# A change to a kernel

A Trainium2 kernel in raw Bass. Each change is traced through the code before it is run; then its result is given, and at the end why.

## The inputs

From the reference program:

~~~python
kernel_name = 'mk_xattn_ffn_d2_seqx_r8_d4d31c'
~~~

The reference program's inputs, by name, type and shape:

~~~text
x: float32 [16, 128, 128]
ctx_1024: float32 [16, 128, 128]
L0_xattn_Wq: float32 [128, 8]
L0_xattn_bq: float32 [8]
L0_xattn_Wout: float32 [128, 128]
L0_xattn_bout: float32 [128]
L0_ffn_fc1_A: float32 [32, 128, 64]
L0_ffn_fc1_B: float32 [32, 64, 512]
L0_ffn_fc2_A: float32 [32, 512, 64]
L0_ffn_fc2_B: float32 [32, 64, 128]
L0_ffn_fc1_logits: float32 [32]
L0_ffn_fc2_logits: float32 [32]
L1_xattn_Wq: float32 [128, 128]
L1_xattn_bq: float32 [128]
L1_xattn_Wk: float32 [128, 128]
L1_xattn_bk: float32 [128]
L1_xattn_Wv: float32 [128, 128]
L1_xattn_bv: float32 [128]
L1_xattn_Wo: float32 [128, 128]
L1_xattn_bo: float32 [128]
L1_ffn_w_r1: float32 [128, 32]
L1_ffn_b_r1: float32 [32]
L1_ffn_w_r2: float32 [32, 8]
L1_ffn_b_r2: float32 [8]
L1_ffn_w_h1: float32 [128, 32]
L1_ffn_b_h1: float32 [32]
L1_ffn_w_h2: float32 [32, 1]
L1_ffn_b_h2: float32 [1]
L1_ffn_expert_w1: float32 [8, 256, 64]
L1_ffn_expert_b1: float32 [8, 64]
L1_ffn_expert_w2: float32 [8, 64, 384]
L1_ffn_expert_b2: float32 [8, 384]
L1_ffn_w_s1: float32 [256, 64]
L1_ffn_b_s1: float32 [64]
L1_ffn_w_s2: float32 [64, 384]
L1_ffn_b_s2: float32 [384]
L1_ffn_shared_weight: float32 []
L1_ffn_w_f1: float32 [128, 256]
L1_ffn_b_f1: float32 [256]
L1_ffn_w_f2: float32 [256, 128]
L1_ffn_b_f2: float32 [128]
L1_ffn_integration_weight: float32 [128]
L1_ffn_mu: float32 [128]
~~~

## The kernel

This version passes the check below. Parts that the changes do not touch are left out, as marked.

~~~python
import numpy as np
import concourse.bass as bass
from concourse import mybir
from contextlib import ExitStack
B, S, D = 16, 128, 128
T = B * S
CH = 512
NCH = T // CH
BPC = CH // S
DH, HEADS = 8, 16
NF = S // 2 + 1
TOPK = int(2 * np.log(256))
PRIM, RANK, FF = 32, 64, 512
KC = PRIM * RANK // 128
FT = FF // 128
E, H, HT = 8, 64, 4
# ... lines 17 to 26 stand in the diff
          ("ew2", 128, HT * 3 * D), ("eb2", 96, 3 * D), ("ws1", 128, 2 * H), ("bs1", H, 1),
          ("ws2", H, 3 * D), ("bs2", 96, 3 * D), ("wf1", 128, 2 * D), ("bf1", 128, 2),
          ("wf2", 128, 2 * D), ("bf2", 128, 1), ("iw", 128, 1), ("mu", 128, 1),
          ("sw", 128, 1), ("sel", E, HT * 128), ("iota", 128, E)]
def columns(layout):
    at, out = 0, {}
    for name, rows, cols in layout:
# ... lines 34 to 36 left out
def build(nc, d_xtok, d_xT, d_ctxT, d_packA, d_packB, d_a1, d_b1, d_a2, d_b2, d_out):
    F, BF, U32 = mybir.dt.float32, mybir.dt.bfloat16, mybir.dt.uint32
    ALU, ACT, AX = mybir.AluOpType, mybir.ActivationFunctionType, mybir.AxisListType
    colA, nA = columns(PACK_A)
# ... lines 41 to 43 left out
    with ctx:
# ... lines 45 to 47 left out
        def sem(name):
            if name not in sems:
                sems[name] = ctx.enter_context(nc.semaphore(name))
            return sems[name]
        xtok_f = sb("xtok", [128, B * D])
        xtok = xtok_f[:, :].rearrange("p (b d) -> p b d", b=B)
        xT = sb("xT", [128, T])
        ctxT = sb("ctxT", [128, T])
        pA = sb("pA", [128, nA])
        pB = sb("pB", [128, nB])
        a1_f = sb("a1", [128, KC * D])
        b1_f = sb("b1", [128, KC * FF])
        a2_f = sb("a2", [128, KC * FF])
        b2_f = sb("b2", [128, KC * D])
        a1 = a1_f[:, :].rearrange("p (k d) -> p k d", k=KC)
        b1 = b1_f[:, :].rearrange("p (k d) -> p k d", k=KC)
        a2 = a2_f[:, :].rearrange("p (k d) -> p k d", k=KC)
        b2 = b2_f[:, :].rearrange("p (k d) -> p k d", k=KC)
        def A(name, a=0, b=None):
            r, at, n = colA[name]
            return pA[0:r, at + a:at + (n if b is None else b)]
        def W(name, a=0, b=None):
            r, at, n = colB[name]
            return pB[0:r, at + a:at + (n if b is None else b)]
        bank = [ctx.enter_context(nc.psum_tensor(f"bank{i}", [128, 512], F)) for i in range(8)]
        hB_f = sb("hB", [128, 2 * FT * CH])
        blk = hB_f[:, :].rearrange("p (n m) -> p n m", m=128)
        qt = hB_f[:, 0:384].rearrange("p (a b c) -> p a b c", a=3, b=B)
        qk = blk[:, 3:5, :]
# ... lines 77 to 95 left out
        kT = sb("kT", [128, T])
        vtok_f = sb("vtok", [128, B * D])
        vtok = vtok_f[:, :].rearrange("p (b d) -> p b d", b=B)
        w1 = sb("w1", [128, FF])
        w2 = sb("w2", [128, FT, D])
# ... lines 101 to 105 left out
        ztok = zz[:, 0:2 * CH].rearrange("p (a b d) -> p a b d", a=2, b=BPC)
# ... lines 107 to 119 left out
        xi = sb("xi", [128, T])
        r1 = sb("r1", [33, 2, CH])
        lg = sb("lg", [128, B, E])
        top = sb("top", [128, B, 8])
        tix = sb("tix", [128, B, 8], U32)
        tif = sb("tif", [128, B, 8])
        rt = sb("rt", [128, 5, B])
        swc = sb("swc", [128, 4])
        cf2 = sb("cf2", [128, 2, B])
        mrep = xtok_f[:, 0:B * 96].bitcast(BF).rearrange("p (a b m) -> p a b m", a=2, b=B)
        identb = sb("identb", [128, 128], BF)
# ... lines 131 to 137 stand in the diff
        brem = b2_f[0:96, 0:12 * D].rearrange("p (q i n) -> p q i n", q=2, i=2)
        iwh = sb("iwh", [128, 1])
        bh2h = sb("bh2h", [128, 1])
        vT = a1_f
        hid = a2_f[:, 0:HT * CH].rearrange("p (f n) -> p f n", f=HT)
        hs = kT[0:H, 3 * CH:4 * CH]
        hm = a2_f[:, HT * CH:3 * HT * CH].rearrange("p (a f n) -> p a f n", a=2, f=HT)
        ew = a2_f[:, 3 * HT * CH:4 * HT * CH].rearrange("p (f n) -> p f n", f=4)
        pw = xtok_f[:, 0:3 * CH].rearrange("p (f n) -> p f n", f=3)
# ... lines 147 to 151 left out
        fh = zz[:, 0:2 * CH].rearrange("p (f n) -> p f n", f=2)
        th = zz[:, 2 * CH:3 * CH]
        h1 = zz[0:32, 3 * CH:4 * CH]
        rr = ctxT[:, 3 * CH:4 * CH]
        res = xT
        def ck(c):
# ... lines 158 to 163 stand in the diff
        for t in range(-1, SLOTS):
# ... lines 165 to 178 stand in the diff
            sp.wait_ge(sem("out"), 16 * NCH)
        @block.gpsimd
        def _(pool):
# ... lines 182 to 185 left out
            pool.memset(r1[32:33, :, :], 1.0).then_inc(sem("r1one"), 1)
            pool.wait_ge(sem("r1one"), 1)
# ... lines 188 to 196 left out
            for s in range(STEPS):
                c = s % NCH
                pool.wait_ge(sem("e0"), s + 1)
# ... lines 200 to 213 stand in the diff
            act.wait_ge(sem("lgn"), 2)
            for i, n in enumerate(("log1", "log2")):
                act.activation(lg_e[:, i, :], A(n), ACT.Exp, bias=lg_n[:, i:i + 1],
                               accum_out=lg_n[:, 2 + i:3 + i]).then_inc(sem("lge"), 1)
# ... lines 218 to 241 stand in the diff
            def z_ffn(c):
                if c >= 2:
                    act.wait_ge(sem("fh_ps"), FT * (c - 1))
                ln_evac("ffn", c, zT[:, c % 2, :])
# ... lines 246 to 249 left out
            def gelus(c, tiles):
                for f in tiles:
                    act.wait_ge(sem("fh_ps"), FT * c + f + 1)
                    if c >= 2:
                        act.wait_ge(sem("fo_ps"), c - 1)
                    act.activation(hB[:, c % 2, f, :], bank[2 + f % 2][:, :], ACT.Gelu_apprx_tanh)\
                        .then_inc(sem("fh"), 1)
# ... lines 257 to 262 left out
            def exps(c):
# ... lines 264 to 266 left out
                for j in range(BPC):
                    act.activation(prob[:, c % 2, j, :], bank[7][:, j * S:(j + 1) * S], ACT.Exp,
                                   bias=nmax[:, c % 2, j:j + 1], accum_out=psum_[:, c % 2, j:j + 1])\
                        .then_inc(sem("prob"), 1)
            def o_evac(c):
                act.wait_ge(sem("o_ps"), c + 1)
                if c >= 2:
                    act.wait_ge(sem("x3_ps"), c - 1)
                act.activation(oT[:, c % 2, :], bank[7][:, :], ACT.Identity, bias=W("bv"))\
                    .then_inc(sem("o"), 1)
            def r1_gelu(c):
# ... lines 278 to 284 stand in the diff
                t = slice(c * BPC, (c + 1) * BPC)
                act.activation(rt[:, 1, t], rt[:, 0, t], ACT.Exp).then_inc(sem("de"), 1)
            def expand_evac(c, ba, bb):
                for k in range(2):
                    act.wait_ge(sem("m_ps"), 2 * c + k + 1)
                    act.activation(m72[:, k, ck(c)], bank[(ba, bb)[k]][0:96, :], ACT.Copy)\
                        .then_inc(sem("m72"), 1)
                for j in range(HT):
# ... lines 293 to 331 stand in the diff
                    if s >= 1:
                        act.wait_ge(sem("f2_ps"), s)
                    act.activation(fh[:, j, :], bank[6 + (j + 1) % 2][:, :], ACT.Gelu,
                                   bias=W("bf1", j, j + 1)).then_inc(sem("fhg"), 1)
# ... lines 336 to 338 left out
                act.activation(h1, bank[7][0:32, :], ACT.Gelu, bias=W("bh1")).then_inc(sem("h1"), 1)
# ... lines 340 to 345 left out
            for s in range(STEPS + 1):
                it2 = s >= NCH
                if s < STEPS:
                    for j in range(HT):
# ... lines 350 to 352 left out
                        act.activation(hid[:, j, :], bank[6 + j % 2][:, :], ACT.Gelu,
                                       bias=W("eb1", j, j + 1)).then_inc(sem("hid"), 1)
# ... lines 355 to 357 left out
                    act.activation(hs, bank[6][0:H, :], ACT.Gelu, bias=W("bs1")).then_inc(sem("hs"), 1)
# ... lines 359 to 367 left out
                        act.wait_ge(sem("sp"), 3 * (s - 1) + k + 1)
# ... lines 369 to 373 left out
                act.activation(ab[:, :, :], ab[:, :, :], ACT.Ln, bias=1.0).then_inc(sem("ln"), 1)
# ... lines 375 to 389 left out
        def _(dve):
# ... lines 391 to 393 left out
                ins.then_inc(sem("dve_chain"), 1)
                dve.wait_ge(sem("dve_chain"), chain[0])
            dve.wait_ge(sem("in_A"), 16)
# ... lines 397 to 402 stand in the diff
            for b in range(B):
                dve.wait_ge(sem("st"), b + 1)
                dve.bn_aggr(mv[:, b, :], st[:, b, :]).then_inc(sem("mv"), 1)
            dve.wait_ge(sem("mv"), B)
            dve.tensor_scalar(veps[:, :], mv[:, :, 1], EPS, None, ALU.add).then_inc(sem("veps"), 1)
            dve.wait_ge(sem("lge"), 2)
            link(dve.reciprocal(lg_n[:, 4:6], lg_n[:, 2:4]))
            for i in range(2):
                for half in range(2):
# ... lines 412 to 420 stand in the diff
            link(dve.tensor_tensor(qt[:, 0], colsum, mean, ALU.mult))
            link(dve.tensor_tensor(qt[:, 1], qps, qt[:, 0], ALU.subtract))
            dve.wait_ge(sem("rstd"), 1)
# ... lines 424 to 432 stand in the diff
            for n, (i, j) in enumerate(((0, 0), (1, 1), (0, 1), (1, 0))):
                last = dve.tensor_tensor_reduce(out=junk[:, n, :], in0=fr[:, i, 0, :], in1=fr[:, j, 1, :],
                                                scale=1.0, scalar=0.0, op0=ALU.mult, op1=ALU.add,
                                                accum_out=red[:, n:n + 1])
                last.then_inc(sem("spec"), 1)
            dve.wait_ge(sem("spec"), 4)
            dve.tensor_scalar(red[:, 4:5], red[:, 0:1], red[:, 1:2], A("a1"), ALU.add, ALU.mult)\
                .then_inc(sem("spec"), 1)
            dve.tensor_scalar(red[:, 5:6], red[:, 3:4], red[:, 2:3], A("a1"), ALU.subtract, ALU.mult)\
# ... lines 442 to 448 left out
            dve.wait_ge(sem("in_a1"), 16)
            dve.tensor_tensor(a1[:, :, :], a1[:, :, :], wcol[:, 0, :].unsqueeze(2).to_broadcast([128, KC, D]),
                              ALU.mult).then_inc(sem("a1s"), 1)
# ... lines 452 to 454 left out
            dve.tensor_scalar(red[:, 6:7], m8[:, 0, 0:1], -1.0, None, ALU.mult).then_inc(sem("negmax"), 1)
# ... lines 456 to 471 left out
            link(dve.tensor_scalar(red[:, 0:2], red[:, 9:11], red[:, 8:9], A("a2"), ALU.mult, ALU.mult))
            wc, ws = red[:, 0:1], red[:, 1:2]
            vc, vs = fr[:, 0, 1, :], fr[:, 1, 1, :]
            dve.tensor_scalar(ab_f[:, 0, :], vs, ws, None, ALU.mult).then_inc(sem("spc"), 1)
            dve.tensor_scalar(ab_f[:, 1, :], vc, ws, None, ALU.mult).then_inc(sem("spc"), 1)
            dve.wait_ge(sem("spc"), 2)
            dve.scalar_tensor_tensor(ab_f[:, 2, :], vc, wc, ab_f[:, 0, :], ALU.mult, ALU.add)\
                .then_inc(sem("abf"), 1)
            dve.scalar_tensor_tensor(ab_f[:, 3, :], vs, wc, ab_f[:, 1, :], ALU.mult, ALU.subtract)\
                .then_inc(sem("abf"), 1)
            dve.wait_ge(sem("in_b2"), 16)
            dve.tensor_tensor(b2[:, :, :], b2[:, :, :], wcol[:, 1, :].unsqueeze(2).to_broadcast([128, KC, D]),
# ... lines 484 to 490 stand in the diff
                    .unsqueeze(2).to_broadcast([128, BPC, HEADS, DH])
# ... lines 492 to 498 stand in the diff
                for j in range(BPC):
                    dve.wait_ge(sem("lst"), BPC * n + j + 1)
                    dve.bn_aggr(lmv[:, n % 2, j, :], lst[:, n % 2, j, :]).then_inc(sem("lmv"), 1)
                dve.wait_ge(sem("lmv"), BPC * (n + 1))
                dve.tensor_scalar(lve[:, n % 2, :], lmv[:, n % 2, :, 1], EPS, None, ALU.add)\
# ... lines 504 to 510 stand in the diff
                for j in range(BPC):
                    dve.tensor_scalar(ztok[:, n % 2, j, :], t[:, j * D:(j + 1) * D], lmv[:, n % 2, j, 0:1],
                                      lrs[:, n % 2, j:j + 1], ALU.subtract, ALU.mult)\
                        .then_inc(sem("ztok"), 1)
            def ffn_add(c):
                dve.wait_ge(sem("fo_ps"), c + 1)
                dve.tensor_tensor(xT[:, ck(c)], bank[4][:, :], xT[:, ck(c)], ALU.add)\
                    .then_inc(sem("x2"), 1)
# ... lines 519 to 530 left out
            def att_pt(c):
                dve.wait_ge(sem("pt_ps"), c + 1)
                if c >= 2:
                    dve.wait_ge(sem("o_ps"), c - 1)
                dve.tensor_copy(pT[:, c % 2], bank[5][:, :].rearrange("p (b k) -> p b k", b=BPC))\
                    .then_inc(sem("pT"), 1)
            def att_add(c):
                dve.wait_ge(sem("x3_ps"), c + 1)
                dve.scalar_tensor_tensor(xT[:, ck(c)], bank[5][:, :], W("bo"), xT[:, ck(c)],
                                         ALU.add, ALU.add).then_inc(sem("x3"), 1)
# ... lines 541 to 547 stand in the diff
                    dve.max(top[:, b, :], lg[:, b, :]).then_inc(sem("top"), 1)
                for b in range(c * BPC, (c + 1) * BPC):
                    dve.wait_ge(sem("top"), b + 1)
                    dve.max_index(tix[:, b, :], top[:, b, :], lg[:, b, :]).then_inc(sem("tix"), 1)
                dve.tensor_tensor(rt[:, 0, t], top[:, t, 1], top[:, t, 0], ALU.subtract).then_inc(sem("dl"), 1)
# ... lines 553 to 562 left out
            def weigh(c):
                t = slice(c * BPC, (c + 1) * BPC)
                dve.wait_ge(sem("de"), c + 1)
                link(dve.tensor_scalar(rt[:, 2, t], rt[:, 1, t], 1.0, None, ALU.add))
                link(dve.reciprocal(rt[:, 3, t], rt[:, 2, t]))
                link(dve.tensor_tensor(rt[:, 4, t], rt[:, 1, t], rt[:, 3, t], ALU.mult))
                for k in range(2):
                    dve.tensor_scalar(cf2[:, k, t], rt[:, 3 + k, t], swc[:, 3:4], None, ALU.mult)\
                        .then_inc(sem("cf2"), 1)
# ... lines 572 to 578 stand in the diff
            ln_stats("ffn", 0)
            ln_scale("ffn", 0)
            dve.wait_ge(sem("in_B"), 16)
            dve.tensor_scalar(bqs[:, :], W("bq"), SCALE, None, ALU.mult).then_inc(sem("bqs"), 1)
            dve.tensor_scalar(iwh[:, :], W("iw"), 0.5, None, ALU.mult).then_inc(sem("consts"), 1)
            dve.tensor_scalar(bh2h[:, :], W("bh2"), 0.5, None, ALU.mult).then_inc(sem("consts"), 1)
            dve.tensor_copy(identb[:, :], ident).then_inc(sem("identb"), 1)
            dve.tensor_copy(selb[:, :], W("sel")).then_inc(sem("selb"), 1)
# ... lines 587 to 590 left out
            def bias_parts():
                for i, n in enumerate(("eb2", "bs2")):
                    link(dve.tensor_copy(bhi[:, 0, i, :], W(n)))
                    link(dve.tensor_tensor(brem[:, 0, i, :], W(n), bhi[:, 0, i, :], ALU.subtract))
                    link(dve.tensor_copy(bhi[:, 1, i, :], brem[:, 0, i, :]))
                    link(dve.tensor_tensor(brem[:, 1, i, :], brem[:, 0, i, :], bhi[:, 1, i, :], ALU.subtract))
                    link(dve.tensor_copy(bhi[:, 2, i, :], brem[:, 1, i, :]))
                    for q in range(3):
# ... lines 599 to 636 stand in the diff
                dve.wait_ge(sem("f2_ps"), s + 1)
                dve.tensor_scalar(rr, bank[6][:, :], W("bf2"), iwh[:, 0:1], ALU.add, ALU.mult)\
                    .then_inc(sem("rr"), 1)
# ... lines 640 to 644 left out
                dve.tensor_tensor(xi[:, ck(c)], xi[:, ck(c)], rr, ALU.add).then_inc(sem("xi"), 1)
                if s >= NCH:
                    dve.wait_ge(sem("xi"), s + 1)
                    dve.tensor_tensor(res[:, ck(c)], xi[:, ck(c)], xT[:, ck(c)], ALU.add)\
                        .then_inc(sem("res"), 1)
            for s in range(STEPS):
# ... lines 651 to 655 left out
                if s >= 1:
                    dve.wait_ge(sem("ew"), 2 * s)
                dve.tensor_scalar(ew[:, 0, :], xi[:, ck(c)], W("mu"), None, ALU.subtract).then_inc(sem("e0"), 1)
# ... lines 659 to 662 left out
                dve.tensor_scalar(ew[:, 1, :], ew[:, 0, :], swc[:, 2:3], None, ALU.mult).then_inc(sem("e1"), 1)
                if s < NCH:
                    dve.wait_ge(sem("me0"), HT * (c + 1))
                    dve.wait_ge(sem("me1"), HT * (c + 1))
# ... lines 667 to 678 left out
                                             ALU.max, ALU.add).then_inc(sem("sp"), 1)
                dve.wait_ge(sem("e1"), s + 1)
                dve.wait_ge(sem("ew"), 2 * s + 2)
                for k in range(3):
                    dve.wait_ge(sem("sp"), 3 * s + k + 1)
# ... lines 684 to 686 left out
                if it2:
                    q = s - NCH
                    dve.wait_ge(sem("pw0"), q + 1)
                    dve.wait_ge(sem("pw"), 2 * q + 2)
                    for k in range(3):
# ... lines 692 to 695 left out
                        dve.scalar_tensor_tensor(ta[:, k, :], ta[:, k, :], 0.5, sm[:, k, :],
                                                 ALU.mult, ALU.subtract).then_inc(sem("vv"), 1)
                        dve.wait_ge(sem("tg"), 3 * s + k + 1)
                        dve.wait_ge(sem("vv"), 3 * q + k + 1)
                        dve.scalar_tensor_tensor(tg[:, k, :], tg[:, k, :], 1.0, ta[:, k, :],
                                                 ALU.add, ALU.mult).then_inc(sem("y"), 1)
                else:
                    for k in range(3):
                        dve.wait_ge(sem("tg"), 3 * s + k + 1)
                        dve.scalar_tensor_tensor(tg[:, k, :], tg[:, k, :], 1.0, sm[:, k, :],
                                                 ALU.add, ALU.mult).then_inc(sem("y"), 1)
                    dve.wait_ge(sem("y"), 3 * s + 3)
                    link(dve.tensor_tensor(sm[:, 0, :], sm[:, 0, :], sm[:, 1, :], ALU.add))
                    dve.scalar_tensor_tensor(vT[:, ck(c)], sm[:, 0, :], -1.0, sm[:, 2, :],
                                             ALU.mult, ALU.subtract).then_inc(sem("v1"), 1)
# ... lines 711 to 715 left out
                dve.scalar_tensor_tensor(xn, tg[:, 0, :], 0.05 if it2 else -0.05, xi[:, ck(c)],
                                         ALU.mult, ALU.add).then_inc(sem("xn"), 1)
            refine(STEPS - 1)
        @block.tensor
        def _(pe):
            def mm(out, lhsT, rhs, start=True, stop=True):
                return pe.matmul(out, lhsT, rhs, start=start, stop=stop)
            pe.wait_ge(sem("ones"), 1)
            pe.wait_ge(sem("in_A"), 16)
# ... lines 725 to 779 stand in the diff
                n = LN[which, c]
                pe.wait_ge(sem("ztok"), BPC * (n + 1))
                if n == 0:
                    pe.wait_ge(sem("w1"), 1)
                else:
                    pe.wait_ge(sem("z"), n)
                for j in range(BPC):
                    last = pe.transpose(bank[6][:, j * 128:(j + 1) * 128], ztok[:, n % 2, j, :], ident)
                last.then_inc(sem("zt_ps"), 1)
            def ffn_up(c, tiles):
                pe.wait_ge(sem("z"), LN["ffn", c] + 1)
                for f in tiles:
                    n = FT * c + f
                    if n >= 2:
                        pe.wait_ge(sem("fh"), n - 1)
                    mm(bank[2 + f % 2][:, :], w1[:, f * 128:(f + 1) * 128], zT[:, c % 2, :])\
                        .then_inc(sem("fh_ps"), 1)
# ... lines 797 to 802 stand in the diff
                              start=f == 0, stop=f == FT - 1)
                last.then_inc(sem("fo_ps"), 1)
            def q_proj(c):
                pe.wait_ge(sem("z"), LN["att", c] + 1)
                if c >= 1:
                    pe.wait_ge(sem("x3"), c)
                mm(bank[5][:, :], W("wq"), z3[:, :]).then_inc(sem("q_ps"), 1)
            def scores(c):
# ... lines 811 to 813 left out
                for j in range(BPC):
                    b = c * BPC + j
                    last = mm(bank[7][:, j * S:(j + 1) * S], qT[:, c % 2, j * S:(j + 1) * S],
                              kT[:, b * S:(b + 1) * S])
                last.then_inc(sem("s_ps"), 1)
            def probs_t(c):
                pe.wait_ge(sem("pn"), c + 1)
                for j in range(BPC):
                    last = pe.transpose(bank[5][:, j * S:(j + 1) * S], pn[:, c % 2, j, :], ident)
                last.then_inc(sem("pt_ps"), 1)
            def att_v(c):
                pe.wait_ge(sem("pT"), c + 1)
                for j in range(BPC):
                    b = c * BPC + j
                    last = mm(bank[7][:, j * S:(j + 1) * S], vtok[:, b, :], pT[:, c % 2, j, :])
                last.then_inc(sem("o_ps"), 1)
            def att_out(c):
                pe.wait_ge(sem("o"), c + 1)
# ... lines 832 to 844 stand in the diff
                for k in range(2):
                    for j in range(BPC):
                        last = mm(bank[(ba, bb)[k]][0:96, j * 128:(j + 1) * 128], mrep[:, k, c * BPC + j, :],
                                  identb[:, :])
                    last.then_inc(sem("m_ps"), 1)
                pe.wait_ge(sem("cf2"), 2 * (c + 1))
                for k in range(2):
                    pe.wait_ge(sem("m72"), 2 * c + k + 1)
                    for j in range(BPC):
                        t = c * BPC + j
                        last = pe.transpose(bank[(ba, bb)[k]][:, j * 128:(j + 1) * 128],
                                            cf2[:, k, t:t + 1].to_broadcast([128, 128]), ident)
                    last.then_inc(sem("c_ps"), 1)
                for j in range(HT):
                    for k in range(2):
                        if j == 0:
                            pe.wait_ge(sem("cb"), 2 * c + k + 1)
                        else:
                            pe.wait_ge(sem(f"me{k}"), HT * c + j)
# ... lines 864 to 923 stand in the diff
            pe.wait_ge(sem("x2"), NCH)
            pe.wait_ge(sem("bparts"), 6)
            def expert_out(s, k, part, out, last_of=None):
                c = s % NCH
                cols = slice(part * D, (part + 1) * D)
                src = m72[:, k - 1, ck(c)] if k else onesb[:, :]
# ... lines 930 to 932 left out
                for j in range(HT):
                    last = mm(out, W("ew2", j * 3 * D + part * D, j * 3 * D + (part + 1) * D),
                              hm[:, k - 1, j, :], start=False, stop=j == HT - 1)
                return last
            def refine_a(s):
                pe.wait_ge(sem("xn"), s + 1)
                for j in range(2):
                    pe.wait_ge(sem("hid"), HT * min(s + 2, STEPS))
# ... lines 941 to 945 left out
                mm(bank[7][0:32, :], W("wh1"), xn).then_inc(sem("h1_ps"), 1)
            def refine_b(s):
                pe.wait_ge(sem("fhg"), 2 * s + 2)
                for j in range(2):
                    last = mm(bank[6][:, :], W("wf2", j * 128, (j + 1) * 128), fh[:, j, :],
# ... lines 951 to 954 left out
            for s in range(STEPS):
                c, it2 = s % NCH, s >= NCH
                if it2:
                    pe.wait_ge(sem("xi"), s - NCH + 1)
                    pe.wait_ge(sem("v1"), s - NCH + 1)
                for j in range(HT + 1):
# ... lines 961 to 972 left out
                    last = mm(out, W(name, o, o + M), xi[:, ck(c)], stop=not it2)
                    if it2:
                        last = mm(out, W(name, wd + o, wd + o + M), vT[:, ck(c)], start=False)
# ... lines 976 to 982 left out
                    pe.wait_ge(sem("me0"), 3 * HT)
                    pe.wait_ge(sem("me1"), 3 * HT)
# ... lines 985 to 987 left out
                        pe.wait_ge(sem("sp"), 3 * (s - 1) + k + 1)
# ... lines 989 to 1014 left out
def kernel(**inputs):
# ... lines 1016 to 1038 left out
    parts.update(
        wq8=g["L0_xattn_Wq"], bq8=rep(g["L0_xattn_bq"]), log1=rep(g["L0_ffn_fc1_logits"]),
        log2=rep(g["L0_ffn_fc2_logits"]), wout=g["L0_xattn_Wout"], bout=col(g["L0_xattn_bout"]),
        wq=g["L1_xattn_Wq"], wk=g["L1_xattn_Wk"], wv=g["L1_xattn_Wv"], wo=g["L1_xattn_Wo"],
        bq=col(g["L1_xattn_bq"]), bk=col(g["L1_xattn_bk"]), bv=col(g["L1_xattn_bv"]), bo=col(g["L1_xattn_bo"]),
        wr1=x("w_r1"), br1=col(x("b_r1"), 32), wr2=np.concatenate([x("w_r2"), x("b_r2")[None]], 0),
# ... lines 1045 to 1056 left out
        for name, (rows, a, cols) in at.items():
# ... lines 1058 to 1080 left out
~~~

## The check

Each version is built for the chip and then run in the instruction-level simulator with its race detector on. The run must end, and the outputs must be finite and agree with the reference within bounds. A version can fail by a data race, a semaphore race, a deadlock, NaN or inf, wrong values, a read of memory that it has not written, or a refusal by the build. The simulator fills memory that was never written with NaN and refuses most reads of bytes that still belong to an earlier tile.

## Change 1, to the kernel above

~~~diff
--- before.py
+++ after.py
@@ -17,10 +17,13 @@
 ITER = 2
 EPS = 1e-5
 NEG = -3.0e38
-PACK_A = [("wq8", 128, DH), ("bq8", 128, DH), ("log1", 128, PRIM), ("log2", 128, PRIM),
+PACK_A = [("wv", 128, D), ("wq8", 128, DH), ("bq8", 128, DH), ("log1", 128, PRIM), ("log2", 128, PRIM),
           ("wout", 128, D), ("cl", 128, NF), ("sl", 128, NF), ("cf", NF, S), ("sf", NF, S),
           ("a1", NF, 1), ("a2", NF, 1), ("bout", 128, 1), ("ident", 128, 128),
-          ("bk", 128, 1), ("wk", 128, D), ("wv", 128, D)]
+          ("bk", 128, 1), ("wk", 128, D)]
+VK = D + DH
+VB = CH // VK
+VG = -(-B // VB)
 PACK_B = [("wq", 128, D), ("wo", 128, D), ("bq", 128, 1), ("bv", 128, 1), ("bo", 128, 1),
           ("wr1", 128, 32), ("br1", 32, 1), ("wr2", 33, E), ("wh1", 128, 32), ("bh1", 32, 1),
           ("wh2", 32, 1), ("bh2", 128, 1), ("ew1", 128, 2 * E * H), ("eb1", 128, HT),
@@ -131,7 +134,7 @@
         selb = sb("selb", [E, HT * 128], BF)
         m72 = sb("m72", [96, 2, T], BF)
         mexp = b1_f[:, :].bitcast(BF).rearrange("p (a f n) -> p a f n", a=2, f=HT)
-        cb = hB_f[:, :].rearrange("p (a n) -> p a n", a=2)
+        cb = hB_f[:, :].rearrange("p (c a n) -> p c a n", c=NCH, a=2)
         onesb = sb("onesb", [96, CH], BF)
         bparts = sb("bparts", [96, 2, 3 * D], BF)
         bhi = a1_f[0:96, 0:9 * D].bitcast(BF).rearrange("p (q i n) -> p q i n", q=3, i=2)
@@ -158,6 +161,8 @@
             return slice(c * CH, (c + 1) * CH)
         ident = A("ident")
         block = ctx.enter_context(nc.Block())
+        def vk_bank(g):
+            return bank[2 + g % 2][:, 0:VB * VK].rearrange("p (b n) -> p b n", b=VB)
         STEPS = ITER * NCH
         SLOTS = NCH + 2
         LN = {}
@@ -165,14 +170,20 @@
             for which, c in (("att", t - 1), ("rt", t - 2), ("ffn", t + 1)):
                 if 0 <= c < NCH:
                     LN[which, c] = len(LN)
+        half = KC // 2
         @block.sync
         def _(sp):
-            for dst, src, name in ((pA[:, :], d_packA, "in_A"), (xtok[:, :, :], d_xtok, "in_xtok"),
-                                   (xT[:, :], d_xT, "in_x"), (ctxT[:, :], d_ctxT, "in_ctx"),
-                                   (a1[:, :, :], d_a1, "in_a1"), (b1[:, :, :], d_b1, "in_b1"),
-                                   (b2[:, :, :], d_b2, "in_b2"), (a2[:, :, :], d_a2, "in_a2"),
-                                   (pB[:, :], d_packB, "in_B")):
+            for dst, src, name in ((pA[:, :], d_packA, "in_A"), (ctxT[:, :], d_ctxT, "in_ctx"),
+                                   (xtok[:, :, :], d_xtok, "in_xtok"), (xT[:, :], d_xT, "in_x"),
+                                   (a1[:, :, :], d_a1, "in_a1"),
+                                   (b1[:, 0:half, :], d_b1[:, 0:half, :], "in_b1_0"),
+                                   (b1[:, half:KC, :], d_b1[:, half:KC, :], "in_b1_1"),
+                                   (b2[:, :, :], d_b2, "in_b2")):
                 sp.dma_start(dst, src).then_inc(sem(name), 16)
+            for f in range(FT):
+                cols = slice(f * 128, (f + 1) * 128)
+                sp.dma_start(a2[:, :, cols], d_a2[:, :, cols]).then_inc(sem(f"in_a2_{f}"), 16)
+            sp.dma_start(pB[:, :], d_packB).then_inc(sem("in_B"), 16)
             for c in range(NCH):
                 sp.wait_ge(sem("res"), c + 1)
                 sp.dma_start(d_out[:, ck(c)], res[:, ck(c)]).then_inc(sem("out"), 16)
@@ -200,14 +211,14 @@
                 if s >= 1:
                     pool.wait_ge(sem("w"), 3 * s)
                 for k in range(2):
-                    pool.tensor_tensor(ew[:, 2 + k, :], ew[:, 0, :], cb[:, k, ck(c)], ALU.mult)\
+                    pool.tensor_tensor(ew[:, 2 + k, :], ew[:, 0, :], cb[:, c, k, :], ALU.mult)\
                         .then_inc(sem("ew"), 1)
                 if s >= NCH:
                     pool.wait_ge(sem("v1"), c + 1)
                     if s > NCH:
                         pool.wait_ge(sem("u"), 3 * (s - NCH))
                     for k in range(2):
-                        pool.tensor_tensor(pw[:, 1 + k, :], vT[:, ck(c)], cb[:, k, ck(c)], ALU.mult)\
+                        pool.tensor_tensor(pw[:, 1 + k, :], vT[:, ck(c)], cb[:, c, k, :], ALU.mult)\
                             .then_inc(sem("pw"), 1)
         @block.scalar
         def _(act):
@@ -218,24 +229,21 @@
             act.wait_ge(sem("cw_ps"), 1)
             act.activation(cw[:, :, :], bank[1][0:NF, 0:2 * D].rearrange("p (a d) -> p a d", a=2),
                            ACT.Copy).then_inc(sem("cw"), 1)
+            for g in range(VG):
+                b0, nb = g * VB, min(VB, B - g * VB)
+                act.wait_ge(sem("v_ps"), g + 1)
+                act.activation(vtok[:, b0:b0 + nb, :], vk_bank(g)[:, 0:nb, 0:D], ACT.Copy)\
+                    .then_inc(sem("v"), 1)
             for c in range(NCH):
                 act.wait_ge(sem("k_ps"), c + 1)
-                act.activation(kT[:, ck(c)], bank[2 + c % 2][:, :], ACT.Identity, bias=A("bk"))\
+                act.activation(kT[:, ck(c)], bank[6 + c % 2][:, :], ACT.Identity, bias=A("bk"))\
                     .then_inc(sem("k"), 1)
-            for c in range(NCH):
-                act.wait_ge(sem("v_ps"), c + 1)
-                act.activation(vtok[:, c * BPC:(c + 1) * BPC, :],
-                               bank[2 + c % 2][:, :].rearrange("p (a d) -> p a d", a=BPC), ACT.Copy)\
-                    .then_inc(sem("v"), 1)
             act.wait_ge(sem("negmax"), 1)
             act.activation(ecor[:, 0, :], cor[:, 0, :], ACT.Exp, bias=red[:, 6:7]).then_inc(sem("ecor"), 1)
             act.wait_ge(sem("w1_ps"), 1)
             act.activation(w1[:, :], bank[6][:, :], ACT.Copy).then_inc(sem("w1"), 1)
             act.wait_ge(sem("y_ps"), 1)
             act.activation(yb[:, :], bank[4][:, 0:128], ACT.Identity, bias=A("bout")).then_inc(sem("yb"), 1)
-            act.wait_ge(sem("w2_ps"), 1)
-            act.activation(w2[:, :, :], bank[7][:, :].rearrange("p (a d) -> p a d", a=FT), ACT.Copy)\
-                .then_inc(sem("w2"), 1)
             def ln_evac(which, c, dst):
                 act.wait_ge(sem("zt_ps"), LN[which, c] + 1)
                 act.activation(dst, bank[6][:, :], ACT.Copy).then_inc(sem("z"), 1)
@@ -278,7 +286,7 @@
                 act.wait_ge(sem("r1_ps"), c + 1)
                 if c >= 2:
                     act.wait_ge(sem("lg_ps"), c - 1)
-                act.activation(r1[0:32, c % 2, :], bank[1][0:32, :], ACT.Gelu, bias=W("br1"))\
+                act.activation(r1[0:32, c % 2, :], bank[4][0:32, :], ACT.Gelu, bias=W("br1"))\
                     .then_inc(sem("r1"), 1)
             def second_exp(c):
                 act.wait_ge(sem("dl"), c + 1)
@@ -293,39 +301,41 @@
                     act.wait_ge(sem("me_ps0"), HT * c + j + 1)
                     act.activation(mexp[:, 0, j, ck(c)], bank[ba][:, :], ACT.Copy).then_inc(sem("me0"), 1)
             z_ffn(0)
+            gelus(0, (0, 1))
+            act.wait_ge(sem("w2_ps"), 1)
+            act.activation(w2[:, :, :], bank[7][:, :].rearrange("p (a d) -> p a d", a=FT), ACT.Copy)\
+                .then_inc(sem("w2"), 1)
+            gelus(0, (2, 3))
             act.wait_ge(sem("bqs"), 1)
             act.activation(swc[:, 0:1], W("sw"), ACT.Exp, scale=-1.0).then_inc(sem("swe"), 1)
             for t in range(SLOTS):
-                f, a, q = t < NCH, 0 <= t - 1 < NCH, 0 <= t - 2 < NCH
-                if f:
+                f, a, q, x = (0 <= t - i < NCH for i in range(4))
+                if x and not f:
+                    second_exp(t - 3)
+                    expand_evac(t - 3, 2, 3)
+                if f and t:
                     gelus(t, (0, 1))
+                if q:
+                    o_evac(t - 2)
                 if a:
                     z_att(t - 1)
-                if f:
+                if f and t:
                     gelus(t, (2,))
                 if a:
                     q_evac(t - 1)
-                if f:
+                if f and t:
                     gelus(t, (3,))
-                if q:
-                    ln_evac("rt", t - 2, xi[:, ck(t - 2)])
-                if t == NCH:
-                    expand_evac(0, 2, 3)
                 if a:
                     exps(t - 1)
-                if t >= 3:
+                if x and f:
                     second_exp(t - 3)
-                if q:
+                    expand_evac(t - 3, 2, 3)
+                if q:
+                    ln_evac("rt", t - 2, xi[:, ck(t - 2)])
                     r1_gelu(t - 2)
                 if t + 1 < NCH:
                     z_ffn(t + 1)
-                if a:
-                    o_evac(t - 1)
-                if t == NCH:
-                    expand_evac(1, 2, 3)
-                if t == NCH + 1:
-                    expand_evac(2, 2, 3)
-                    second_exp(3)
+            second_exp(NCH - 1)
             def refine1(s):
                 for j in range(2):
                     act.wait_ge(sem("f1_ps"), 2 * s + j + 1)
@@ -397,6 +407,13 @@
             for i, n in enumerate(("log1", "log2")):
                 dve.tensor_reduce(lg_n[:, i:i + 1], A(n), AX.X, ALU.max, negate=True)\
                     .then_inc(sem("lgn"), 1)
+            for g in range(VG):
+                b0, nb = g * VB, min(VB, B - g * VB)
+                dve.wait_ge(sem("v_ps"), g + 1)
+                dve.tensor_tensor(qk[:, 1, b0 * DH:(b0 + nb) * DH].rearrange("p (b c) -> p b c", c=DH),
+                                  vk_bank(g)[:, 0:nb, D:VK],
+                                  A("bq8").unsqueeze(1).to_broadcast([128, nb, DH]), ALU.add)\
+                    .then_inc(sem("k8"), 1)
             dve.wait_ge(sem("in_xtok"), 16)
             for b in range(B):
                 dve.bn_stats(st[:, b, :], xtok[:, b, :]).then_inc(sem("st"), 1)
@@ -412,9 +429,8 @@
                     p = slice(64 * half, 64 * half + 64)
                     dve.tensor_scalar(wcol[p, i, :], lg_e[p, i, half:PRIM:2], lg_n[p, 4 + i:5 + i], None,
                                       ALU.mult).then_inc(sem("wcol"), 1)
-            dve.wait_ge(sem("qk_ps"), 1)
+            dve.wait_ge(sem("q8_ps"), 1)
             qps = bank[0][:, 0:128].rearrange("p (b c) -> p b c", c=DH)
-            kps = bank[0][:, 128:256].rearrange("p (b c) -> p b c", c=DH)
             colsum = bank[0][:, 256:264].unsqueeze(1).to_broadcast([128, B, DH])
             mean = mv[:, :, 0:1].to_broadcast([128, B, DH])
             bq_b = A("bq8").unsqueeze(1).to_broadcast([128, B, DH])
@@ -424,9 +440,7 @@
             link(dve.tensor_tensor(qt[:, 2], qt[:, 1], rstd[:, :].unsqueeze(2).to_broadcast([128, B, DH]),
                                    ALU.mult))
             dve.tensor_tensor(qk[:, 0, :].rearrange("p (b c) -> p b c", c=DH), qt[:, 2], bq_b, ALU.add)\
-                .then_inc(sem("qk"), 1)
-            dve.tensor_tensor(qk[:, 1, :].rearrange("p (b c) -> p b c", c=DH), kps, bq_b, ALU.add)\
-                .then_inc(sem("qk"), 1)
+                .then_inc(sem("q8"), 1)
             dve.wait_ge(sem("dft_ps"), 1)
             link(dve.tensor_copy(fr[:, :, :, :],
                                  bank[4][0:NF, :].rearrange("p (a b n) -> p a b n", a=2, b=2)))
@@ -484,7 +498,6 @@
                               ALU.mult).then_inc(sem("b2s"), 1)
             dve.wait_ge(sem("yb"), 1)
             dve.wait_ge(sem("in_x"), 16)
-            dve.wait_ge(sem("qk_ps"), 1)
             for c in range(NCH):
                 xv = xT[:, ck(c)].rearrange("p (b h c) -> p b h c", b=BPC, h=HEADS)
                 yv = yb[:, c * BPC * DH:(c + 1) * BPC * DH].rearrange("p (b c) -> p b c", b=BPC)\
@@ -492,7 +505,7 @@
                 dve.tensor_tensor(xv, xv, yv, ALU.add).then_inc(sem("x1"), 1)
             def ln_stats(which, c):
                 n = LN[which, c]
-                t = bank[0]
+                t = bank[n % 2]
                 dve.wait_ge(sem("tok_ps"), n + 1)
                 for j in range(BPC):
                     dve.bn_stats(lst[:, n % 2, j, :], t[:, j * D:(j + 1) * D]).then_inc(sem("lst"), 1)
@@ -504,7 +517,7 @@
                     .then_inc(sem("lve"), 1)
             def ln_scale(which, c):
                 n = LN[which, c]
-                t = bank[0]
+                t = bank[n % 2]
                 dve.wait_ge(sem("lrs"), n + 1)
                 if n >= 2:
                     dve.wait_ge(sem("zt_ps"), n - 1)
@@ -541,7 +554,7 @@
             def route(c):
                 t = slice(c * BPC, (c + 1) * BPC)
                 dve.wait_ge(sem("lg_ps"), c + 1)
-                dve.tensor_copy(lg[:, t, :], bank[1][:, 0:BPC * E].rearrange("p (b e) -> p b e", b=BPC))\
+                dve.tensor_copy(lg[:, t, :], bank[4][:, 0:BPC * E].rearrange("p (b e) -> p b e", b=BPC))\
                     .then_inc(sem("lg"), 1)
                 dve.wait_ge(sem("lg"), c + 1)
                 for b in range(c * BPC, (c + 1) * BPC):
@@ -572,7 +585,7 @@
             def expand_evac(c, ba, bb):
                 for k in range(2):
                     dve.wait_ge(sem("c_ps"), 2 * c + k + 1)
-                    dve.tensor_copy(cb[:, k, ck(c)], bank[(ba, bb)[k]][:, :]).then_inc(sem("cb"), 1)
+                    dve.tensor_copy(cb[:, c, k, :], bank[(ba, bb)[k]][:, :]).then_inc(sem("cb"), 1)
                 for j in range(HT):
                     dve.wait_ge(sem("me_ps1"), HT * c + j + 1)
                     dve.tensor_copy(mexp[:, 1, j, ck(c)], bank[bb][:, :]).then_inc(sem("me1"), 1)
@@ -599,38 +612,37 @@
                         p = slice(32 * q, 32 * q + 32)
                         dve.tensor_copy(bparts[p, i, :], bhi[p, q, i, :]).then_inc(sem("bparts"), 1)
             for t in range(SLOTS):
-                f, a, q = t < NCH, 0 <= t - 1 < NCH, 0 <= t - 2 < NCH
+                f, a, q, x = (0 <= t - i < NCH for i in range(4))
+                if t == 0:
+                    bias_parts()
+                if q:
+                    att_pt(t - 2)
                 if a:
                     ln_stats("att", t - 1)
                     ln_scale("att", t - 1)
-                if q:
+                if x and not f:
+                    weigh(t - 3)
+                    expand_evac(t - 3, 2, 3)
+                if q:
+                    att_add(t - 2)
                     ln_stats("rt", t - 2)
-                    ln_scale("rt", t - 2)
-                if t == NCH:
-                    expand_evac(0, 2, 3)
-                if t == 0:
-                    bias_parts()
                 if a:
                     att_max(t - 1)
+                if q:
+                    ln_scale("rt", t - 2)
+                if a:
                     att_norm(t - 1)
-                if t >= 3:
+                if x and f:
                     weigh(t - 3)
+                    expand_evac(t - 3, 2, 3)
                 if f:
                     ffn_add(t)
                 if t + 1 < NCH:
                     ln_stats("ffn", t + 1)
                     ln_scale("ffn", t + 1)
-                if a:
-                    att_pt(t - 1)
                 if q:
                     route(t - 2)
-                if a:
-                    att_add(t - 1)
-                if t == NCH:
-                    expand_evac(1, 2, 3)
-                if t == NCH + 1:
-                    expand_evac(2, 2, 3)
-                    weigh(3)
+            weigh(NCH - 1)
             dve.wait_ge(sem("consts"), 2)
             def refine(s):
                 c = s % NCH
@@ -725,55 +737,57 @@
             mm(bank[1][0:NF, 0:D], A("cl"), A("wout"))
             mm(bank[1][0:NF, D:2 * D], A("sl"), A("wout")).then_inc(sem("cw_ps"), 1)
             mm(bank[0][:, 256:264], ones[:, :], A("wq8"))
-            pe.wait_ge(sem("in_x"), 16)
-            for b in range(B):
-                mm(bank[0][:, b * DH:(b + 1) * DH], xT[:, b * S:(b + 1) * S], A("wq8"))
             pe.wait_ge(sem("in_ctx"), 16)
-            for b in range(B):
-                last = mm(bank[0][:, 128 + b * DH:128 + (b + 1) * DH], ctxT[:, b * S:(b + 1) * S], A("wq8"))
-            last.then_inc(sem("qk_ps"), 1)
+            for g in range(VG):
+                if g >= 2:
+                    pe.wait_ge(sem("v"), g - 1)
+                    pe.wait_ge(sem("k8"), g - 1)
+                for j in range(min(VB, B - g * VB)):
+                    b = g * VB + j
+                    last = mm(vk_bank(g)[:, j, :], ctxT[:, b * S:(b + 1) * S],
+                              pA[:, colA["wv"][1]:colA["wv"][1] + VK])
+                last.then_inc(sem("v_ps"), 1)
             for c in range(NCH):
                 if c >= 2:
                     pe.wait_ge(sem("k"), c - 1)
-                mm(bank[2 + c % 2][:, :], A("wk"), ctxT[:, ck(c)]).then_inc(sem("k_ps"), 1)
-            pe.wait_ge(sem("qk"), 2)
+                mm(bank[6 + c % 2][:, :], A("wk"), ctxT[:, ck(c)]).then_inc(sem("k_ps"), 1)
+            pe.wait_ge(sem("in_x"), 16)
+            for b in range(B):
+                last = mm(bank[0][:, b * DH:(b + 1) * DH], xT[:, b * S:(b + 1) * S], A("wq8"))
+            last.then_inc(sem("q8_ps"), 1)
+            pe.wait_ge(sem("k8"), VG)
+            pe.wait_ge(sem("q8"), 1)
             mm(bank[4][0:NF, 0:256], A("cl"), qk[:, :, :])
             mm(bank[4][0:NF, 256:512], A("sl"), qk[:, :, :]).then_inc(sem("dft_ps"), 1)
-            for c in range(NCH):
-                pe.wait_ge(sem("k"), min(c + 3, NCH))
-                if c >= 2:
-                    pe.wait_ge(sem("v"), c - 1)
-                for j in range(BPC):
-                    b = c * BPC + j
-                    last = mm(bank[2 + c % 2][:, j * D:(j + 1) * D], ctxT[:, b * S:(b + 1) * S], A("wv"))
-                last.then_inc(sem("v_ps"), 1)
             pe.wait_ge(sem("reB"), 2)
             mm(bank[5][0:NF, 0:128], reB[:, 0, :], A("cf"), stop=False)
             mm(bank[5][0:NF, 0:128], reB[:, 1, :], A("sf"), start=False).then_inc(sem("cor_ps"), 1)
             pe.wait_ge(sem("a1s"), 1)
-            pe.wait_ge(sem("in_b1"), 16)
+            pe.wait_ge(sem("k"), NCH)
             for k in range(KC):
+                if k % half == 0:
+                    pe.wait_ge(sem(f"in_b1_{k // half}"), 16)
                 last = mm(bank[6][:, :], a1[:, k, :], b1[:, k, :], start=k == 0, stop=k == KC - 1)
             last.then_inc(sem("w1_ps"), 1)
             pe.wait_ge(sem("abf"), 2)
             pe.wait_ge(sem("cw"), 1)
             mm(bank[4][:, 0:128], cw[:, 0, :], ab_f[:, 2, :], stop=False)
             mm(bank[4][:, 0:128], cw[:, 1, :], ab_f[:, 3, :], start=False).then_inc(sem("y_ps"), 1)
-            pe.wait_ge(sem("b2s"), 1)
-            pe.wait_ge(sem("in_a2"), 16)
-            for f in range(FT):
+            def compose_w2(f):
+                pe.wait_ge(sem(f"in_a2_{f}"), 16)
                 for k in range(KC):
                     last = mm(bank[7][:, f * D:(f + 1) * D], a2[:, k, f * 128:(f + 1) * 128], b2[:, k, :],
                               start=k == 0, stop=k == KC - 1)
-            last.then_inc(sem("w2_ps"), 1)
+                if f == FT - 1:
+                    last.then_inc(sem("w2_ps"), 1)
             def ln_tok(which, c, ready):
                 n = LN[which, c]
                 pe.wait_ge(sem(ready), c + 1)
-                if n >= 1:
-                    pe.wait_ge(sem("ztok"), BPC * n)
+                if n >= 2:
+                    pe.wait_ge(sem("ztok"), BPC * (n - 1))
                 for j in range(BPC):
                     t = c * BPC + j
-                    last = pe.transpose(bank[0][:, j * 128:(j + 1) * 128], xT[:, t * 128:(t + 1) * 128],
+                    last = pe.transpose(bank[n % 2][:, j * 128:(j + 1) * 128], xT[:, t * 128:(t + 1) * 128],
                                         ident)
                 last.then_inc(sem("tok_ps"), 1)
             def ln_zt(which, c):
@@ -797,6 +811,8 @@
             def ffn_down(c):
                 if c >= 1:
                     pe.wait_ge(sem("x2"), c)
+                if c >= 3:
+                    pe.wait_ge(sem("lg"), c - 2)
                 for f in range(FT):
                     pe.wait_ge(sem("fh"), FT * c + f + 1)
                     last = mm(bank[4][:, :], w2[:, f, :], hB[:, c % 2, f, :],
@@ -832,13 +848,14 @@
                 mm(bank[5][:, :], W("wo"), oT[:, c % 2, :]).then_inc(sem("x3_ps"), 1)
             def router1(c):
                 pe.wait_ge(sem("z"), LN["rt", c] + 1)
+                pe.wait_ge(sem("x2"), min(c + 3, NCH))
                 if c >= 1:
                     pe.wait_ge(sem("lg"), c)
-                mm(bank[1][0:32, :], W("wr1"), xi[:, ck(c)]).then_inc(sem("r1_ps"), 1)
+                mm(bank[4][0:32, :], W("wr1"), xi[:, ck(c)]).then_inc(sem("r1_ps"), 1)
             def router2(c):
                 pe.wait_ge(sem("r1"), c + 1)
                 for j in range(BPC):
-                    last = mm(bank[1][:, j * E:(j + 1) * E], r1[:, c % 2, j * 128:(j + 1) * 128], W("wr2"))
+                    last = mm(bank[4][:, j * E:(j + 1) * E], r1[:, c % 2, j * 128:(j + 1) * 128], W("wr2"))
                 last.then_inc(sem("lg_ps"), 1)
             def expand(c, ba, bb):
                 pe.wait_ge(sem("mrep"), 6 * (c + 1))
@@ -864,60 +881,66 @@
                         mm(bank[(ba, bb)[k]][:, :], selb[:, j * 128:(j + 1) * 128], m72[0:E, k, ck(c)])\
                             .then_inc(sem(f"me_ps{k}"), 1)
             pe.wait_ge(sem("cw"), 1)
-            pe.wait_ge(sem("v"), NCH)
+            pe.wait_ge(sem("v"), VG)
+            pe.wait_ge(sem("b2s"), 1)
+            compose_w2(0)
+            ln_tok("ffn", 0, "x1")
+            compose_w2(1)
+            ln_zt("ffn", 0)
+            compose_w2(2)
+            ffn_up(0, (0, 1))
+            compose_w2(3)
+            ffn_up(0, (2, 3))
             pe.wait_ge(sem("w2"), 1)
-            ln_tok("ffn", 0, "x1")
-            ln_zt("ffn", 0)
-            pe.wait_ge(sem("in_B"), 16)
-            pe.wait_ge(sem("r1one"), 1)
-            pe.wait_ge(sem("identb"), 1)
-            pe.wait_ge(sem("selb"), 1)
             for t in range(SLOTS):
-                f, a, q = t < NCH, 0 <= t - 1 < NCH, 0 <= t - 2 < NCH
+                f, a, q, x = (0 <= t - i < NCH for i in range(4))
+                if t == 1:
+                    pe.wait_ge(sem("in_B"), 16)
+                if t == 2:
+                    pe.wait_ge(sem("r1one"), 1)
+                    pe.wait_ge(sem("identb"), 1)
+                    pe.wait_ge(sem("selb"), 1)
+                if q:
+                    probs_t(t - 2)
                 if a:
                     ln_tok("att", t - 1, "x2")
-                if f:
+                if x and not f:
+                    pe.wait_ge(sem("me0"), HT * (t - 3))
+                    pe.wait_ge(sem("me1"), HT * (t - 3))
+                    expand(t - 3, 2, 3)
+                if f and t:
                     ffn_up(t, (0, 1))
+                if q:
+                    att_v(t - 2)
                 if a:
                     ln_zt("att", t - 1)
                 if q:
-                    ln_tok("rt", t - 2, "x3")
-                if f:
+                    att_out(t - 2)
+                if f and t:
                     ffn_up(t, (2,))
                 if a:
                     q_proj(t - 1)
-                if f:
+                if f and t:
                     ffn_up(t, (3,))
                 if q:
-                    ln_zt("rt", t - 2)
+                    ln_tok("rt", t - 2, "x3")
                 if a:
                     scores(t - 1)
-                if t == NCH:
+                if x and f:
                     pe.wait_ge(sem("fh"), FT * NCH)
-                    expand(0, 2, 3)
+                    expand(t - 3, 2, 3)
                 if f:
                     ffn_down(t)
                 if q:
+                    ln_zt("rt", t - 2)
+                if t + 1 < NCH:
+                    ln_tok("ffn", t + 1, "x1")
+                if q:
                     router1(t - 2)
                 if t + 1 < NCH:
-                    ln_tok("ffn", t + 1, "x1")
-                if a:
-                    probs_t(t - 1)
+                    ln_zt("ffn", t + 1)
                 if q:
                     router2(t - 2)
-                if t + 1 < NCH:
-                    ln_zt("ffn", t + 1)
-                if a:
-                    att_v(t - 1)
-                    att_out(t - 1)
-                if t == NCH:
-                    pe.wait_ge(sem("me0"), HT)
-                    pe.wait_ge(sem("me1"), HT)
-                    expand(1, 2, 3)
-                if t == NCH + 1:
-                    pe.wait_ge(sem("me0"), 2 * HT)
-                    pe.wait_ge(sem("me1"), 2 * HT)
-                    expand(2, 2, 3)
             pe.wait_ge(sem("z"), 3 * NCH)
             pe.wait_ge(sem("x3"), NCH)
             pe.wait_ge(sem("lg"), NCH)
~~~

### Trace

1. Hunks in order.
 - PACK_A puts `wv` directly before `wq8`. VK=136, VB=512//136=3, VG=6.
 - `cb` becomes [p, c, a, n] over `hB_f`.
 - `vk_bank` views banks 2 and 3. `half`=8.
 - The loads are reordered. b1 comes in two DMAs and a2 in four, each with its own semaphore; pB comes last.
 - Pool indexes `cb[:, c, k, :]`.
 - ACT evacuates v per group, and k from banks 6/7. The w2 evacuation moves between the gelus of chunk 0. The slot loop is re-pipelined, and `r1_gelu` reads bank 4.
 - DVE gains the `k8` adds and drops the `qk_ps` waits. LN uses `bank[n % 2]`, route uses bank 4, and attention's tail runs one slot later.
 - PE mirrors all of this with `compose_w2`.

2. Fused V/K8 matmul. The operand `pA[:, colA["wv"][1]:... + VK]` spans wv (128) and wq8 (8), which are adjacent in the new list. Each output is 136 columns and three make 408, inside one bank. Trips:
 - g=0 and g=1 do not wait.
 - g=2 waits `v`>=1 and `k8`>=1, so both readers of g=0 have left bank 2.
 - g=5 has b0=15, nb=1, and waits for 4.
 The DFT waits `k8`>=6 and `q8`>=1, which covers both halves of `qk`.

3. Could ACT and DVE meet in that bank? Both wait `v_ps` g+1. ACT reads `vk_bank(g)[:, 0:nb, 0:D]` and DVE reads `[:, 0:nb, D:VK]`, with nothing between them. These are two reads at disjoint columns, so no value can be changed in memory. The Trainium skill's PSUM page says that ScalarE and VectorE reads of one bank and quadrant collide on silicon too. This is the serious open point: it fails only if the check counts read against read as a bank conflict. No write is unordered here, since PE returns to a bank only after both counts.

4. Banks 6, 7, 0 and 1. k chunks use 6+c%2 with `k`>=c-1. w1 into bank 6 waits `k`>=4. compose_w2 into bank 7 follows that. Bank 0 holds colsum at 256:264 and q at 0:128. DVE reads them after `q8_ps`, and PE waits `q8` before any LN. Bank 1 held cw; PE waits `cw` before the first odd LN. The x1 adds overwrite xT, which PE reads for q8; DVE has already waited `q8_ps` earlier in its stream, so the removed wait is covered.

5. Interleaved w2. `compose_w2` reads `b2` until f=3, while `brem` is `b2_f[0:96, 0:12 * D]` and `bias_parts()` writes it at t=0. Formerly the whole of w2 preceded `ln_tok`; now DVE passes `tok_ps`>=1 after compose_w2(0) alone. What holds bias_parts back? ACT now issues the w2 evacuation (waiting `w2_ps`) before `gelus(0, (2, 3))` and before the `swe` activation. DVE later uses `swc[:, 3:4]` in weigh and `swc[:, 2:3]` in the `for s in range(STEPS)` loop with no printed wait, so a `swe` wait must stand earlier; lines 587 to 590, just ahead of bias_parts, are left out. If it is there, swe follows w2_ps and the bytes are free. The printed lines do not show that line itself, so this remains a residual risk and not a finding.

6. Does the start-up stall? PE runs compose(0), tok, compose(1), zt, compose(2), ffn_up(0,1), compose(3), then ffn_up(2,3), which waits `fh`>=1 and 2. ACT gives z, gelu 0 and 1, then w2, then gelu 2 and 3. PE waits `w2` only after ffn_up(2,3). ACT's `bqs` comes from DVE after in_B, with no dependency on w2. No cycle.
 Does gelu 0 overwrite scratch in hB? gelu needs z, which needs ztok, which follows all four x1 adds on DVE; qk, fr and their kind were consumed before.

7. LN order. LN gives ffn0=0, ffn1=1, att0=2, ffn2=3, att1=4, rt0=5, ffn3=6, att2=7, rt1=8, att3=9, rt2=10, rt3=11. Each slot on PE, DVE and ACT keeps att, rt, ffn. `ln_tok` n waits `ztok`>=4(n-1), so the n-2 user of that bank is finished.

8. Middle trip t=2.
 - PE: probs_t(0), tok att1, ffn_up(2,0..1), att_v(0), zt att1, att_out(0), ffn_up 2, q_proj(1), ffn_up 3, tok rt0, scores(1), ffn_down(2), zt rt0, tok ffn3, router1(0), zt ffn3, router2(0).
 - ACT: gelus, o_evac(0), z_att(1), gelu, q_evac(1), gelu, exps(1), ln_evac rt0, r1_gelu(0), z_ffn(3).
 - DVE: att_pt(0), LN att1, att_add(0), stats rt0, att_max(1), scale rt0, att_norm(1), ffn_add(2), LN ffn3, route(0).
 Each wait points to an earlier item: q_proj(1) wants x3>=1 from att_add(0), which needs att_out(0) only; router1(0) wants x2>=3 from ffn_add(2). It advances.
 Bank 5 passes probs, pT, x3, q in order. Bank 7 passes scores, prob, att_v, o. The internal waits of scores, q_evac and z_att are left out.

9. Bank 4 sharing. router1(c) waits x2>=min(c+3,4) and lg>=c. ffn_down(3) waits lg>=1, met by route(0) at the end of t=2. router2 follows `r1`. Each handover has its wait.

10. Expansion at t=3. `cb` c=0 covers columns 0 to 1023, that is hB[:,0,0..1]; ffn_down(3) still reads hB[:,1], columns 2048 to 4095. The last reader of hB[:,0] is ffn_down(2), before `x2`=3. c=2 falls in hB[:,1], written at t=5 after x2=4. That is what the new layout is for, and Pool uses the same indices. Banks 2/3: PE waits `fh`>=16 at t=3, then me0/me1 >=4 and 8. second_exp(0) wants dl>=1 from route(0), a slot earlier; weigh wants its `de`. At t=4 and 5 all three engines take the expansion before att_v and att_add, consistently. The last `second_exp(3)` and `weigh(3)` follow route(3).

11. DMA and names. b1 halves are awaited at k=0 and k=8, and each a2 column slice before its compose. PE waits in_B at t=1, before wq is first used; ffn 0 reads no pB. ACT's first pB use follows `bqs`, which follows in_B. No renamed semaphore is waited on under its old name in a printed line.

12. Weighing. The order and counts hold on every printed path. The riskiest new access is brem over b2 during compose_w2, closed by ACT's `act.wait_ge(sem("w2_ps"), 1)` ahead of swe, if DVE's swe wait is where its uses imply. Next is the paired ACT/DVE read of banks 2/3, which would count as a race only if reads against reads are reported. Since neither access writes, the forecast is a pass, with a data race the main alternative.

Verdict before the run: it passes the check (chance of passing: 62 in 100).

### Result

The version failed with a data race.

~~~text
PsumBankConflict: PSUM bank conflict (core 0): Activation READ(bank2) and the earlier DVE READ(bank2) both use PSUM bank 2, partitions 0-31, and nothing orders them: the earlier instruction is DVE instruction #3 and engine Activation is only synchronized with DVE instructions through #2.
Prior Instruction I-787 : DVE TensorTensor wait:S[v_ps]>=1 out=[dt.float32@hB_set+512:[[4096, 128], [1, 24]]] in=[dt.float32@bank2_set+128:[[512, 128], [136, 3], [1, 8]], dt.float32@pA_set+136:[[982, 128], [0, 3], [1, 8]]] op=AluOpType.add  update:S[k8]++1
Current Instruction I-165 : ACT Activation wait:S[v_ps]>=1 out=[dt.float32@vtok_set:[[2048, 128], [1, 384]]] in=[dt.float32@bank2_set:[[512, 128], [136, 3], [1, 128]], 0, 1, 0] func=ActivationFunctionType.Copy  update:S[v]++1
~~~

## Trying a fix

Step 3 found it: with both waiting only for `v_ps`>=1, Activation I-165 reads columns 0:128 of each 136-column block of bank 2 and DVE I-787 columns 128:136 of each, unordered. ACT has to wait for `k8` of the same group, g + 1, before each `vk_bank(g)` read, bank 3 included.

~~~diff
--- before.py
+++ after.py
@@ -233,4 +233,5 @@
                 b0, nb = g * VB, min(VB, B - g * VB)
                 act.wait_ge(sem("v_ps"), g + 1)
+                act.wait_ge(sem("k8"), g + 1)
                 act.activation(vtok[:, b0:b0 + nb, :], vk_bank(g)[:, 0:nb, 0:D], ACT.Copy)\
                     .then_inc(sem("v"), 1)
~~~

DVE adds to `k8` once per group, so ACT's read of group g now follows DVE's read. The next reuse of the bank by PE waits for both counts. The DVE adds need only `v_ps` and earlier work, so no cycle arises. What remains is a fault that this one hid, above all `brem` written over `b2` if the left-out `swe` wait is elsewhere, or a left-out wait in the re-pipelined slots. A pass is more likely than not. Chance of passing: 73 in 100.

The patched version passed the check.

The run confirms that the added `k8` wait removes the reported conflict and that the new order does not deadlock; the patched version was not run on a chip. The patch cures the fault. It gives up only the overlap of ACT's copy with DVE's add on the same group, and that overlap was the fault. The forecast's doubt about the `swe` wait rested on left-out lines; no fault showed there.

## Why change 1 failed

Two engines that use one PSUM bank and quadrant need an order between them, reads against reads included. The rule comes from the message, and the Trainium skill's PSUM page agrees.

Before the change DVE alone read the k product, from bank 0, and ACT alone read v, from banks 2 and 3.

A run on the chip would go wrong if the two reads overlap: the page reports `PSUM_COLLISION`, status 1004 and mostly wrong data for colliding readers.

The trace in hindsight. Step 3 found the exact pair and cited the page's statement, then left it open: "it fails only if the check counts read against read as a bank conflict." Step 12 discounted it with "Since neither access writes". That assumed the check's data races concern writes only. Step 12's "The order and counts hold on every printed path" is false for this pair, whose order is missing in the printed waits, and it was wrong to rank `brem` over `b2` as the riskier access. The printed waits decided it before the run. Step 3 is right that no value in memory changes, but that does not make the reads safe, since a colliding reader can itself get wrong data.

Step 5 raised a second doubt, `brem` over `b2`; the patched version leaves those lines as they are and passed, so the check found no fault there.

To carry over. When one PSUM bank's result is split between ScalarE and VectorE, check that a semaphore orders the two reads; a shared wait on the matmul and disjoint columns do not suffice, because reads of one bank and quadrant collide.
